# A change to a kernel

A Trainium2 kernel in raw Bass. Each change is traced through the code before it is run; then its result is given, and at the end why.

## The inputs

From the reference program:

~~~python
kernel_name = 'mk_seq_postln_d1_jaxref_r4_234f24'
~~~

The reference program's inputs, by name, type and shape:

~~~text
L0_attn_x: float32 [8, 512, 256]
L0_attn_Wq: float32 [256, 256]
L0_attn_Wk: float32 [256, 256]
L0_attn_Wv: float32 [256, 512]
L0_attn_Wg: float32 [256, 512]
L0_attn_Wo: float32 [512, 256]
L0_attn_gn_weight: float32 [128]
L0_ffn_w_gate: int32 [768, 256]
L0_ffn_w_up: int32 [768, 256]
L0_ffn_w_down: int32 [256, 768]
~~~

## The kernel

This version passes the check below. Parts that the changes do not touch are left out, as marked.

~~~python
from contextlib import ExitStack
import numpy as np
import concourse.bass as bass
from concourse import mybir
F32 = mybir.dt.float32
F32R = mybir.dt.float32r
I32 = mybir.dt.int32
ALU = mybir.AluOpType
ACT = mybir.ActivationFunctionType
P = 128
D = 256
KD = D // P
H = 4
DK = 64
DV = 128
V = H * DV
HID = 768
HB = HID // P
SEQ = 512
TS = SEQ // P
EPS = 1e-5
ROPE_BASE = 10000.0
SCALE = float(np.float32(1.0 / 127.0))
X1T_LAG, DOWN_LAG = 3, 6
WARM_UP, FILL = 2, 1
FFN_LAG = 4
def rope_tables():
# ... lines 28 to 35 left out
    full = full.reshape(TS, P, 2, 2 * H, DK // 2).transpose(1, 0, 2, 3, 4)
    return np.ascontiguousarray(full.astype(f32))
def build_block(nc, xT, x, w_proj, w_o, gn, w_ffn, rope, out):
# ... lines 39 to 45 stand in the diff
            return ctx.enter_context(nc.sbuf_tensor(name, shape, dt))
        def bank(name):
# ... lines 48 to 51 left out
        NFP = 6
# ... lines 53 to 57 left out
        ident = sb("ident", [P, P])
        v_sb = sb("v_sb", [P, 2, V])
# ... lines 60 to 75 left out
        ones = sb("ones", [P, P])
        xT_hi = sb("xT_hi", [P, 2, KD, 2 * P], F32R)
        xT_lo = sb("xT_lo", [P, 2, KD, 2 * P], F32R)
        qk = sb("qk", [P, 2, 512])
        qkT = sb("qkT", [P, 4, P])
        k_hi, k_lo = sb("k_hi", [P, 256], F32R), sb("k_lo", [P, 256], F32R)
        attn = sb("attn", [P, H, P])
# ... lines 83 to 85 left out
        x1 = sb("x1", [P, 4, D])
# ... lines 87 to 94 left out
        wide_rows = sb("wide_rows", [P, NFP])
# ... lines 96 to 109 left out
        z2 = wo_raw[:, 0:2, :]
        act_g, h_full, x2, x1_late = (
            wf_int[:, c * 512:(c + n) * 512].bitcast(F32).rearrange("p (r n) -> p r n", r=rings)
            for c, n, rings in ((0, 1, 2), (1, 1, 2), (2, 1, 2), (3, 2, 4)))
# ... lines 114 to 124 left out
        b_rows = [bank("b_rows0"), bank("b_rows1")]
        b_turn = bank("b_turn")
        b_head = [bank("b_head0"), bank("b_head1")]
        b_state = bank("b_state")
        b_ffn = [bank("b_ffn0"), bank("b_ffn1")]
# ... lines 130 to 139 left out
        low_squared, wide_summed, wide_known = sem("low_squared"), sem("wide_summed"), sem("wide_known")
        xT_high, xT_split = sem("xT_high"), sem("xT_split")
        qk_done, v_done, g_done = sem("qk_done"), sem("v_done"), sem("g_done")
        rot_parts, rotated = sem("rot_parts"), sem("rotated")
        qkT_done, qkT_kept = sem("qkT_done"), sem("qkT_kept")
        v_copied, g_gated = sem("v_copied"), sem("g_gated")
        kv_high, kv_split = sem("kv_high"), sem("kv_split")
        scores_done, masked = sem("scores_done"), sem("masked")
        o_done, state_done = sem("o_done"), sem("state_done")
        state_kept = sem("state_kept")
        squared, ms_ready, rms_ready, y_ready = sem("squared"), sem("ms_ready"), sem("rms_ready"), sem("y_ready")
        yT_done, yT_high, yT_split = sem("yT_done"), sem("yT_high"), sem("yT_split")
        wo_done, z1_ready, z1_stats, z1_moments = sem("wo_done"), sem("z1_ready"), sem("z1_stats"), sem("z1_moments")
        z1_var, z1_rstd, x1_ready = sem("z1_var"), sem("z1_rstd"), sem("x1_ready")
        x1T_done, x1T_high, x1T_split = sem("x1T_done"), sem("x1T_high"), sem("x1T_split")
# ... lines 155 to 157 left out
        h_ready = [sem(f"h_ready{j}") for j in range(3)]
        h_high = [sem(f"h_high{j}") for j in range(3)]
        h_split = [sem(f"h_split{j}") for j in range(3)]
        down_done, z2_ready, z2_stats, z2_moments = sem("down_done"), sem("z2_ready"), sem("z2_stats"), sem("z2_moments")
# ... lines 162 to 169 left out
        def exists(n, lo=0):
            return not isinstance(n, int) or lo <= n < NT
        def is_slot(s, n):
# ... lines 173 to 190 stand in the diff
            with eng.Fori(FIRST_LOOP, NSEQ - 1) as q:
                for t in range(TS):
                    slot(TS * q + t, q, t, True)
            for s in range(NT - TS, NT):
                slot(s, s // TS, s % TS, s + 2 < NT)
            drain()
        def back(q, t, lag):
            d = t - lag
            return q + d // TS, d % TS
        block = ctx.enter_context(nc.Block())
        @block.sync
        def _(sp):
# ... lines 203 to 230 left out
            def slot(s, q, t):
# ... lines 232 to 237 left out
                m = s - 3
                if t % 2 == 0 and exists(m) and (not isinstance(s, int) or m + 4 < NT):
# ... lines 240 to 248 stand in the diff
                for s in range(NT, LAST):
                    slot(s, s // TS, s % TS)
                for r in range(2):
                    sp.wait_ge(stored[r], 16 * (NT // 2))
            walk_and_drain(sp, lambda s, q, t, ahead: slot(s, q, t), drain)
        @block.tensor
        def _(pe):
            def wait_bank(s, k, stages):
                n, banks = len(stages), 2 if len(stages) == len(row_stages) else 1
                for d in range(banks, 6 * n, banks):
                    back_slots, stage = divmod(k - d, n)
                    lag, read = stages[stage]
                    m = s + back_slots - lag
# ... lines 262 to 269 stand in the diff
                    (sh, sl), (mh, ml) = stat[i], mov[i]
                    passes = [(sh, mh), (sh, ml), (sl, mh)]
                    passes = [p for p in passes if p[0] is not None and p[1] is not None]
                    for j, (a, b) in enumerate(passes):
                        mm = pe.matmul(dst, a, b, start=(i == 0 and j == 0 and not begun),
                                       stop=(i == n - 1 and j == len(passes) - 1 and not more),
# ... lines 276 to 287 stand in the diff
                    return
                ring, at = (t // 2) % 2, (t % 2) * P
                stat = [(xT_hi[:, ring, k, at:at + P], xT_lo[:, ring, k, at:at + P]) for k in range(KD)]
# ... lines 291 to 305 stand in the diff
                        pe.matmul(dst[:], stat[k][0], mov[k][0], start=k == 0, stop=False, skip_group_check=True)
                        pe.matmul(dst[:], stat[k][1], mov[k][0], start=False, stop=False, skip_group_check=True)
                        pe.wait_ge(wp_split, KD * c + k + 1)
                        mm = pe.matmul(dst[:], stat[k][0], mov[k][1], start=False, stop=k == KD - 1,
                                       skip_group_check=True)
                else:
                    mm = split_product(dst[:], stat, mov)
                mm.then_inc(done, 1)
            def recall_and_score(s, q, t):
                n, (qn, tn) = s - 1, back(q, t, 1)
                if exists(n):
# ... lines 317 to 320 left out
                    if tn > 0:
                        pe.wait_ge(state_kept, states_to(qn, tn - 1))
# ... lines 323 to 325 left out
                    for h in range(H):
# ... lines 327 to 342 stand in the diff
                if not exists(n):
                    return
                pe.wait_ge(masked, n + 1)
                pe.wait_ge(v_copied, n + 1)
                for h in range(H):
                    mm = pe.matmul(o_of(h), attn[:, h, :], v_sb[:, tn % 2, h * DV:(h + 1) * DV],
# ... lines 349 to 355 stand in the diff
                    pe.wait_ge(kv_split, states_to(qn, tn))
                    for pr in range(2):
                        cols, vals = slice(pr * P, (pr + 1) * P), slice(pr * 256, (pr + 1) * 256)
                        mm = split_product(b_state[:, vals], [(k_hi[:, cols], k_lo[:, cols])],
# ... lines 360 to 373 stand in the diff
            def gate_up_block(s, q, t, j, wide):
                if not ffn_slot(s):
                    return
# ... lines 377 to 383 stand in the diff
                    pe.wait_ge(h_ready[j + 1], f)
                mov = [(x1T_hi[:, ring, k, :], x1T_lo[:, ring, k, :]) for k in range(KD)]
                for kind in range(2):
                    stat = [(gate_up(wf_hi, k, kind, hb), gate_up(wf_lo, k, kind, hb) if wide else None)
                            for k in range(KD)]
                    mm = split_product(dst[:, kind * 256:(kind + 1) * 256], stat, mov)
                mm.then_inc(ffn_done[j], 1)
            def attention_out(s, q, t):
                n = s - 2
                if exists(n):
# ... lines 394 to 513 stand in the diff
                rest(False)
# ... lines 515 to 517 left out
        def _(act):
            def split_xT(s, q, t):
                ring, at = t // 2, (t % 2) * P
                act.wait_ge(xT_in[ring], 16 * (q + 1))
                if exists(s - 4):
                    act.wait_ge(g_done, s - 3)
                act.copy(xT_hi[:, ring, :, at:at + P], xT_raw[:, ring, :, at:at + P]).then_inc(xT_high, 1)
            def keep_qk(s, q, t):
                n = s - 1
# ... lines 527 to 533 stand in the diff
                if exists(n):
                    act.wait_ge(x1_ready, n + 1)
                    if is_slot(s, FFN_LAG):
                        act.wait_ge(low_squared, NFP - 2)
                    if exists(n - 4):
                        act.wait_ge(z2_ready, n - 3)
                    act.copy(x1_late[:, tn, :], x1[:, tn, :]).then_inc(x1_kept, 1)
            def copy_v(s, q, t):
                if exists(s):
                    act.wait_ge(v_done, s + 1)
# ... lines 544 to 550 stand in the diff
                    act.wait_ge(v_copied, s + 1)
                    if exists(s - 1):
                        act.wait_ge(state_done, states_to(*back(q, t, 1)))
                    act.copy(k_hi[:], qk[:, t % 2, 256:512])
                    act.copy(v_hi[:], v_sb[:, t % 2]).then_inc(kv_high, 1)
            def split_x1T(s, q, t):
                n = s - X1T_LAG
                if exists(n):
                    ring, at = ((t - 3) // 2) % 2, ((t - 3) % 2) * P
                    act.wait_ge(x1T_done, n + 1)
# ... lines 561 to 567 stand in the diff
                    if exists(s - 2):
                        act.wait_ge(y_ready, s - 1)
                    act.activation(g_sb[:, t % 2], g_bank(s, t)[:], ACT.Silu).then_inc(g_gated, 1)
            def split_y(s, q, t):
                n = s - 2
                if exists(n):
                    act.wait_ge(yT_done, n + 1)
                    if exists(n - 1):
                        act.wait_ge(wo_done, n)
                    act.copy(yT_hi[:], b_turn[:]).then_inc(yT_high, 1)
# ... lines 578 to 607 left out
            def split_h(s, t, j):
                if not ffn_slot(s):
                    return
                hb, u, f = 3 * (t % 2) + j, (3 * t + j) % 2, s - FFN_LAG
                act.wait_ge(h_ready[j], f + 1)
                if exists(f - 4):
                    act.wait_ge(down_done, f - 2 if t % 2 == 0 else f - 3)
                act.copy(h_hi[:, ((t - FFN_LAG) // 2) % 2, hb], h_full[:, u]).then_inc(h_high[j], 1)
            def split_ffn(c):
                act.wait_ge(wf_in[c], 16)
                act.copy(wf_hi[:, ffn_kept(c)], wf_int[:, ffn_part(c)]).then_inc(wf_high, 1)
            def sum_low_ffn(c):
                act.wait_ge(wf_split, c + 1)
                act.activation(wf_int[:, ffn_part(c)].bitcast(F32), wf_lo[:, ffn_kept(c)].bitcast(F32), ACT.Square,
                               accum_out=wide_rows[:, c:c + 1]).then_inc(low_squared, 1)
# ... lines 623 to 625 left out
            split_xT(1, 0, 1)
            for c in range(3):
                for k in range(KD):
# ... lines 629 to 703 stand in the diff
            def split_w_proj(c, k):
                dve.wait_ge(wp_high, KD * c + k + 1)
# ... lines 706 to 709 left out
            def split_ffn(c):
                part, kept = ffn_part(c), ffn_kept(c)
                dve.wait_ge(wf_high, c + 1)
                dve.tensor_tensor(wf_lo[:, kept], wf_int[:, part], wf_hi[:, kept].bitcast(F32),
                                  ALU.subtract).then_inc(wf_split, 1)
            def split_wo():
                dve.wait_ge(wo_scaled, 1)
                dve.tensor_copy(wo_hi[:], wo_raw[:]).then_inc(wo_high, 1)
                dve.wait_ge(wo_high, 1)
# ... lines 719 to 725 stand in the diff
            def moments_2(n, tn, waited=False):
                if exists(n):
                    if not waited:
# ... lines 729 to 739 stand in the diff
                        dve.wait_ge(rotated, s)
                    both = rope_sb[:, t, 0].unsqueeze(2).broadcast_to((P, 2 * H, 2, DK // 2))
                    dve.tensor_tensor(halves(rot_c[:]), halves(row_bank(t, 0)[:]), both, ALU.mult)
            def rotate_sin(s, q, t):
                if exists(s):
# ... lines 745 to 747 left out
                    last.then_inc(rot_parts, 1)
# ... lines 749 to 754 stand in the diff
                    for e, sign in ((0, ALU.subtract), (1, ALU.add)):
                        last = dve.tensor_tensor(halves(qk[:, t % 2])[:, :, e], halves(rot_c[:])[:, :, e],
                                                 halves(rot_s[:])[:, :, e], sign)
                    last.then_inc(rotated, 1)
            def hidden(s, t, j):
                if not ffn_slot(s):
# ... lines 761 to 766 stand in the diff
                    dve.wait_ge(h_split[j + 1], f)
                dve.tensor_tensor(h_full[:, u], b_ffn[u][:, 256:512], act_g[:, u], ALU.mult).then_inc(h_ready[j], 1)
            def norm_1(s, q, t):
# ... lines 770 to 799 left out
            def split_x1T(s, q, t):
                n = s - X1T_LAG
                if exists(n):
# ... lines 803 to 809 stand in the diff
                if exists(n):
                    dve.wait_ge(yT_high, n + 1)
                    dve.tensor_tensor(yT_lo[:], b_turn[:], yT_hi[:].bitcast(F32), ALU.subtract).then_inc(yT_split, 1)
            def gated_output(s, q, t):
# ... lines 814 to 834 left out
            def moments_1(n, waited=False):
                if exists(n):
                    if not waited:
                        dve.wait_ge(z1_stats, n + 1)
                    dve.bn_aggr(mv1[:], st1[:]).then_inc(z1_moments, 1)
            def residual_2(s, q, t):
                n, tn = s - DOWN_LAG, back(q, t, DOWN_LAG)[1]
                if exists(n):
                    dve.wait_ge(down_done, n + 1)
# ... lines 844 to 952 stand in the diff
            walk_and_drain(dve, lambda s, q, t, ahead: slot(s, q, t), drain)
        @block.gpsimd
        def _(pool):
# ... lines 956 to 966 left out
            def split_xT(s, q, t):
                ring, at = t // 2, (t % 2) * P
                pool.wait_ge(xT_high, s + 1)
                pool.tensor_tensor(xT_lo[:, ring, :, at:at + P], xT_raw[:, ring, :, at:at + P],
                                   xT_hi[:, ring, :, at:at + P].bitcast(F32), ALU.subtract).then_inc(xT_split, 1)
            def split_h(s, t, j):
                if not ffn_slot(s):
                    return
                u, hb = (3 * t + j) % 2, 3 * (t % 2) + j
                ring = ((t - FFN_LAG) // 2) % 2
                pool.wait_ge(h_high[j], s - FFN_LAG + 1)
                pool.tensor_tensor(h_lo[:, ring, hb], h_full[:, u], h_hi[:, ring, hb].bitcast(F32),
                                   ALU.subtract).then_inc(h_split[j], 1)
            def split_kv(s, q, t):
                if exists(s) and t < TS - 1:
                    pool.wait_ge(kv_high, states_to(q, t))
                    pool.tensor_tensor(k_lo[:], qk[:, t % 2, 256:512], k_hi[:].bitcast(F32), ALU.subtract)
                    pool.tensor_tensor(v_lo[:], v_sb[:, t % 2], v_hi[:].bitcast(F32), ALU.subtract).then_inc(kv_split, 1)
# ... lines 985 to 999 left out
            def inv_std_1(s, q, t):
                inv_std(s - 2, z1_moments, z1_var, z1_rstd, mv1[:], ve1[:], rs1[:])
            def inv_std_2(s, q, t):
                r = back(q, t, DOWN_LAG + 1)[1] % 2
                inv_std(s - DOWN_LAG - 1, z2_moments, z2_var, z2_rstd, mv2[:, r], ve2[:, r], rs2[:, r])
            def scale_wo():
# ... lines 1006 to 1008 left out
                pool.tensor_tensor(flat, flat, gn_sb[:, 0:1].broadcast_to((P, H * D)), ALU.mult).then_inc(wo_scaled, 1)
# ... lines 1010 to 1055 stand in the diff
    import concourse.bacc as bacc
# ... lines 1057 to 1080 left out
~~~

## The check

Each version is built for the chip and then run in the instruction-level simulator with its race detector on. The run must end, and the outputs must be finite and agree with the reference within bounds. A version can fail by a data race, a semaphore race, a deadlock, NaN or inf, wrong values, a read of memory that it has not written, or a refusal by the build. The simulator fills memory that was never written with NaN and refuses most reads of bytes that still belong to an earlier tile.

## Change 1, to the kernel above

~~~diff
--- before.py
+++ after.py
@@ -39,7 +39,7 @@
     tokens = x.shape[0]
     NT = tokens // P
     NSEQ = NT // TS
-    LAST = NT + DOWN_LAG + 1
+    LAST = NT + DOWN_LAG + 2
     FIRST_LOOP = 2
     with ExitStack() as ctx:
         def sb(name, shape, dt=F32):
@@ -173,18 +173,24 @@
             return isinstance(s, int) and s == n
         def ffn_slot(s):
             return not isinstance(s, int) or FFN_LAG <= s < NT + FFN_LAG
-        def sparse(s):
-            return isinstance(s, int) and 0 <= s < FFN_LAG
         def states_to(q, t):
             return 3 * q + min(t + 1, TS - 1)
         def row_bank(t, k):
             return b_rows[(5 * t + k) % 2]
         def without_down(s):
-            return isinstance(s, int) and s < DOWN_LAG
+            return isinstance(s, int) and s <= DOWN_LAG
+        def v_bank(s, t):
+            return b_ffn[1] if is_slot(s, 0) else row_bank(t, 1 if without_down(s) else 2)
+        def g_bank(s, t):
+            return b_ffn[0] if is_slot(s, 0) else row_bank(t, 3)
         def wo_bank(s, t):
-            return row_bank(t, 4 if without_down(s) else 3)
-        def g_bank(s, t):
-            return b_ffn[0] if is_slot(s, 0) else row_bank(t, 2)
+            return b_rows[1] if is_slot(s, NT) else b_rows[0] if is_slot(s, NT + 1) else row_bank(t, 4)
+        def down_bank(s, t):
+            if isinstance(s, int) and s >= NT - 1:
+                return b_rows[(1, 0, 1, 0, 1, 0, 1)[s - NT + 1]]
+            return row_bank(t + 1, 1)
+        def x1_bank(s, t):
+            return b_state if isinstance(s, int) and s >= NT else b_ffn[(3 * t) % 2]
         def walk_and_drain(eng, slot, drain):
             for s in range(FIRST_LOOP * TS):
                 slot(s, s // TS, s % TS, s + 2 < NT)
@@ -240,9 +246,9 @@
                     qm, tm = back(q, t, 3)
                     sp.wait_ge(z1_ready, m + 1)
                     load_x(2 * qm + tm // 2 + 2, tm // 2)
-                n = s - DOWN_LAG - 1
-                if exists(n):
-                    tn = back(q, t, DOWN_LAG + 1)[1]
+                n = s - DOWN_LAG - 2
+                if exists(n):
+                    tn = back(q, t, DOWN_LAG + 2)[1]
                     sp.wait_ge(x2_ready, n + 1)
                     sp.dma_start(out[bass.ds(n * P, P), :], x2[:, tn % 2, :]).then_inc(stored[tn % 2], 16)
             def drain():
@@ -262,8 +268,8 @@
                     if exists(m):
                         pe.wait_ge(read, m + 1)
                         return
-            row_stages = [(0, rot_parts), (0, v_copied), (0, g_gated), (2, z1_ready), (DOWN_LAG, z2_ready)]
-            turn_stages = [(1, qkT_kept), (X1T_LAG, x1T_split), (2, yT_split)]
+            row_stages = [(0, rot_parts), (DOWN_LAG + 1, z2_ready), (0, v_copied), (0, g_gated), (2, z1_ready)]
+            turn_stages = [(2, yT_split), (0, qkT_kept)]
             def split_product(dst, stat, mov, begun=False, more=False):
                 n = len(stat)
                 for i in range(n):
@@ -276,12 +282,11 @@
                                    skip_group_check=begun or more)
                 return mm
             def turn_qk(s, q, t):
-                n, tn = s - 1, back(q, t, 1)[1]
-                if exists(n):
-                    pe.wait_ge(rotated, n + 1)
-                    wait_bank(s, 0, turn_stages)
+                if exists(s):
+                    pe.wait_ge(rotated, s + 1)
+                    wait_bank(s, 1, turn_stages)
                     for b in range(4):
-                        mm = pe.transpose(b_turn[:, b * P:(b + 1) * P], qk[:, tn % 2, b * P:(b + 1) * P], ident[:])
+                        mm = pe.transpose(b_turn[:, b * P:(b + 1) * P], qk[:, t % 2, b * P:(b + 1) * P], ident[:])
                     mm.then_inc(qkT_done, 1)
             def project(s, q, t, c, done):
                 if not exists(s):
@@ -291,15 +296,20 @@
                 mov = [(wp_hi[:, c, k, :], wp_lo[:, c, k, :]) for k in range(KD)]
                 if c == 0:
                     pe.wait_ge(xT_split, s + 1)
-                if is_slot(s, 1) and c == 1:
-                    pe.wait_ge(rot_parts, 1)
-                elif without_down(s - 1) and c == 0 and exists(s - 1):
-                    pe.wait_ge(v_copied, s)
-                elif without_down(s - 1) and c == 1 and exists(s - 3):
-                    pe.wait_ge(z1_ready, s - 2)
-                elif not is_slot(s, 0):
-                    wait_bank(s, c, row_stages)
-                dst = g_bank(s, t) if c == 2 else row_bank(t, c)
+                if is_slot(s, 0):
+                    pass
+                elif without_down(s):
+                    if c == 0 and s > 1:
+                        pe.wait_ge(g_gated, s)
+                    if c == 1 and exists(s - 3):
+                        pe.wait_ge(z1_ready, s - 2)
+                    elif c == 1:
+                        pe.wait_ge(rot_parts, s)
+                    if c == 2:
+                        pe.wait_ge(v_copied, s + 1)
+                else:
+                    wait_bank(s, (0, 2, 3)[c], row_stages)
+                dst = (row_bank(t, 0), v_bank(s, t), g_bank(s, t))[c]
                 if is_slot(s, 0):
                     for k in range(KD):
                         pe.wait_ge(wp_high, KD * c + k + 1)
@@ -327,16 +337,18 @@
                         mm = pe.matmul(scores_of(h), qkT[half(h), 2 + h // 2], qkT[half(h), h // 2],
                                        start=(tn == 0 and h < 2), stop=True, skip_group_check=True)
                     mm.then_inc(scores_done, 1)
-            def turn_x1(s, q, t, free=None):
+            def turn_x1(s, q, t):
                 n, tn = s - X1T_LAG, back(q, t, X1T_LAG)[1]
                 if exists(n):
                     pe.wait_ge(x1_ready, n + 1)
-                    if free:
-                        pe.wait_ge(*free)
-                    else:
-                        wait_bank(s, 1, turn_stages)
+                    if isinstance(s, int) and s >= NT:
+                        pe.wait_ge(state_kept, 3 * NSEQ)
+                        pe.wait_ge(x1T_split, n)
+                    elif ffn_slot(s - 1):
+                        pe.wait_ge(h_ready[1], s - FFN_LAG)
+                    dst = x1_bank(s, t)
                     for k in range(KD):
-                        mm = pe.transpose(b_turn[:, k * P:(k + 1) * P], x1[:, tn, k * P:(k + 1) * P], ident[:])
+                        mm = pe.transpose(dst[:, k * P:(k + 1) * P], x1[:, tn, k * P:(k + 1) * P], ident[:])
                     mm.then_inc(x1T_done, 1)
             def retain(s, q, t):
                 n, (qn, tn) = s - 1, back(q, t, 1)
@@ -349,7 +361,7 @@
                                    start=False, stop=True, skip_group_check=True)
                 mm.then_inc(o_done, 1)
             def update_state(s, q, t):
-                n, (qn, tn) = s - 1, back(q, t, 1)
+                n, (qn, tn) = s - 2, back(q, t, 2)
                 if exists(n) and tn < TS - 1:
                     if tn == 0 and exists(n - 2):
                         pe.wait_ge(state_kept, states_to(qn, tn) - 1)
@@ -360,14 +372,11 @@
                                            [(v_hi[:, vals], v_lo[:, vals])], begun=(tn > 0 or pr > 0),
                                            more=(tn < TS - 2))
                     mm.then_inc(state_done, 1)
-            def turn_y(s, q, t, free=None):
+            def turn_y(s, q, t):
                 n = s - 2
                 if exists(n):
                     pe.wait_ge(y_ready, n + 1)
-                    if free:
-                        pe.wait_ge(*free)
-                    else:
-                        wait_bank(s, 2, turn_stages)
+                    wait_bank(s, 0, turn_stages)
                     for h in range(H):
                         mm = pe.transpose(b_turn[:, h * P:(h + 1) * P], y[:, h * P:(h + 1) * P], ident[:])
                     mm.then_inc(yT_done, 1)
@@ -377,7 +386,7 @@
                 f, ring = s - FFN_LAG, ((t - FFN_LAG) // 2) % 2
                 hb, dst = 3 * (t % 2) + j, b_ffn[(3 * t + j) % 2]
                 if j == 0:
-                    pe.wait_ge(x1T_split, s - 2 if t % 2 == 0 else s - 3)
+                    pe.wait_ge(x1T_split, min(s - 2, NT) if isinstance(s, int) else s - 2)
                 if j == 2:
                     pe.wait_ge(h_ready[0], f + 1)
                 elif exists(f - 1):
@@ -394,120 +403,120 @@
                     pe.wait_ge(yT_split, n + 1)
                     if is_slot(s, 2):
                         pe.wait_ge(wo_split, 1)
-                    wait_bank(s, 4 if without_down(s) else 3, row_stages)
+                    if without_down(s):
+                        pe.wait_ge(rot_parts, s + 1)
+                    elif is_slot(s, NT) or is_slot(s, NT + 1):
+                        pe.wait_ge(z2_ready, s - DOWN_LAG)
+                    else:
+                        wait_bank(s, 4, row_stages)
                     stat = [(yT_hi[:, h * P:(h + 1) * P], yT_lo[:, h * P:(h + 1) * P]) for h in range(H)]
                     mov = [(wo_hi[:, h, :], wo_lo[:, h, :]) for h in range(H)]
                     split_product(wo_bank(s, t)[:, 0:D], stat, mov).then_inc(wo_done, 1)
-            def down(s, q, t, wide, parts=(0, 1, 2)):
+            def down(s, q, t, wide, parts=(0, 1, 2), free=None):
                 n = s - DOWN_LAG
                 if not exists(n):
                     return
                 ring, at = ((t - DOWN_LAG) // 2) % 2, (t % 2) * P
                 if 0 in parts:
-                    wait_bank(s, 4, row_stages)
+                    if free:
+                        pe.wait_ge(*free)
+                    else:
+                        wait_bank(s + 1, 1, row_stages)
                 for j in parts:
                     pe.wait_ge(h_split[j], s - FFN_LAG if t % 2 == 0 else s - FFN_LAG - 1)
                     stat = [(h_hi[:, ring, hb, at:at + P], h_lo[:, ring, hb, at:at + P]) for hb in (j, 3 + j)]
                     mov = [(down_w(wf_hi, hb), down_w(wf_lo, hb) if wide else None) for hb in (j, 3 + j)]
-                    mm = split_product(row_bank(t, 4)[:, 0:D], stat, mov, j > 0, j < 2)
+                    mm = split_product(down_bank(s, t)[:, 0:D], stat, mov, j > 0, j < 2)
                 if 2 in parts:
                     mm.then_inc(down_done, 1)
             def sum_wide():
                 pe.wait_ge(low_squared, NFP)
-                pe.matmul(b_ffn[0][:, 0:NFP], ones[:], wide_rows[:], start=True, stop=True).then_inc(wide_summed, 1)
+                pe.wait_ge(x1T_split, 1)
+                pe.matmul(b_ffn[1][:, 0:NFP], ones[:], wide_rows[:], start=True, stop=True).then_inc(wide_summed, 1)
             def warm(n):
                 for _ in range(n):
-                    pe.matmul(b_ffn[1][:], ones[:], attn[:].rearrange("p a b -> p (a b)"), start=True, stop=True)
-            def first_half(s, q, t, wide):
-                if not is_slot(s, 1):
-                    turn_qk(s, q, t)
+                    pe.matmul(b_state[:], ones[:], attn[:].rearrange("p a b -> p (a b)"), start=True, stop=True)
+            def to_projections(s, q, t, wide):
+                q1, t1 = q, t - 1
                 project(s, q, t, 0, qk_done)
                 if is_slot(s, 1):
-                    turn_qk(s, q, t)
-                gate_up_block(s - 1, q, t - 1, 2, wide)
+                    turn_qk(0, 0, 0)
+                update_state(s, q, t)
+                gate_up_block(s - 1, q1, t1, 1, wide)
+                down(s - 1, q1, t1, wide)
                 project(s, q, t, 1, v_done)
                 if is_slot(s, 0):
                     warm(FILL)
+                gate_up_block(s - 1, q1, t1, 2, wide)
                 recall_and_score(s, q, t)
-                if not is_slot(s, X1T_LAG):
-                    turn_x1(s, q, t)
-                project(s, q, t, 2, g_done)
-                if is_slot(s, X1T_LAG):
-                    turn_x1(s, q, t)
-                if is_slot(s, 2):
-                    turn_y(s, q, t)
-                retain(s, q, t)
+                turn_x1(s, q, t)
+                turn_y(s, q, t)
                 if is_slot(s, FFN_LAG):
                     sum_wide()
-                if not is_slot(s, 2):
-                    turn_y(s, q, t)
-                update_state(s, q, t)
-            def second_half(s, q, t, wide):
+                project(s, q, t, 2, g_done)
+            def to_outputs(s, q, t):
+                attention_out(s, q, t)
+                retain(s, q, t)
+                if not is_slot(s, 0):
+                    turn_qk(s, q, t)
+            def slot(s, q, t, wide):
+                to_projections(s, q, t, wide)
                 gate_up_block(s, q, t, 0, wide)
-                gate_up_block(s, q, t, 1, wide)
-                attention_out(s, q, t)
-                down(s, q, t, wide)
-            def slot(s, q, t, wide):
-                first_half(s, q, t, wide)
-                second_half(s, q, t, wide)
-            def last_slot(wide):
-                s, q, t = NT - 1, NSEQ - 1, TS - 1
-                first_half(s, q, t, wide)
-                gate_up_block(s, q, t, 0, wide)
-                turn_qk(NT, NSEQ, 0)
-                attention_out(s, q, t)
-                gate_up_block(s, q, t, 1, wide)
-                down(s, q, t, wide, (0,))
-                recall_and_score(NT, NSEQ, 0)
-                down(s, q, t, wide, (1, 2))
-                turn_y(NT, NSEQ, 0, free=(qkT_kept, NT))
-                retain(NT, NSEQ, 0)
+                to_outputs(s, q, t)
             def drain(wide):
                 q = NSEQ
                 at = lambda t: (NT + t, q, t)
+                update_state(*at(0))
+                gate_up_block(*at(-1), 1, wide)
+                down(*at(-1), wide, free=(z1_ready, NT - 2))
                 gate_up_block(*at(-1), 2, wide)
-                turn_x1(*at(0), free=(yT_split, NT - 1))
-                down(*at(0), wide, (0, 1))
+                recall_and_score(*at(0))
+                turn_x1(*at(0))
+                turn_y(*at(0))
+                down(*at(0), wide, (0, 1), free=(g_gated, NT))
+                retain(*at(0))
+                gate_up_block(*at(0), 0, wide)
                 attention_out(*at(0))
                 down(*at(0), wide, (2,))
-                gate_up_block(*at(0), 0, wide)
-                turn_y(*at(1), free=(x1T_split, NT - 2))
                 gate_up_block(*at(0), 1, wide)
+                gate_up_block(*at(0), 2, wide)
+                turn_y(*at(1))
+                gate_up_block(*at(1), 0, wide)
+                gate_up_block(*at(1), 1, wide)
                 attention_out(*at(1))
-                gate_up_block(*at(0), 2, wide)
-                turn_x1(*at(1), free=(yT_split, NT))
-                gate_up_block(*at(1), 0, wide)
-                down(*at(1), wide)
-                gate_up_block(*at(1), 1, wide)
-                turn_x1(*at(2), free=(x1T_split, NT - 1))
+                turn_x1(*at(1))
                 gate_up_block(*at(1), 2, wide)
-                down(*at(2), wide, (0,))
+                down(*at(1), wide, free=(z1_ready, NT - 1))
+                turn_x1(*at(2))
+                down(*at(2), wide, free=(z1_ready, NT))
                 gate_up_block(*at(2), 0, wide)
                 gate_up_block(*at(2), 1, wide)
-                down(*at(2), wide, (1,))
+                down(*at(3), wide, (0,), free=(z2_ready, NT - 4))
                 gate_up_block(*at(2), 2, wide)
-                down(*at(2), wide, (2,))
+                down(*at(3), wide, (1,))
                 for j in range(3):
                     gate_up_block(*at(3), j, wide)
-                for t in (3, 4, 5):
-                    down(*at(t), wide)
+                down(*at(3), wide, (2,))
+                down(*at(4), wide, (0, 1), free=(z2_ready, NT - 3))
+                down(*at(5), wide, (0, 1), free=(z2_ready, NT - 2))
+                down(*at(4), wide, (2,))
+                down(*at(5), wide, (2,))
             def rest(wide):
-                second_half(FFN_LAG, FFN_LAG // TS, FFN_LAG % TS, wide)
+                gate_up_block(FFN_LAG, FFN_LAG // TS, FFN_LAG % TS, 0, wide)
                 for s in range(FFN_LAG + 1, FIRST_LOOP * TS):
                     slot(s, s // TS, s % TS, wide)
                 with pe.Fori(FIRST_LOOP, NSEQ - 1) as q:
                     for t in range(TS):
                         slot(TS * q + t, q, t, wide)
-                for s in range(NT - TS, NT - 1):
+                for s in range(NT - TS, NT):
                     slot(s, s // TS, s % TS, wide)
-                last_slot(wide)
                 drain(wide)
             pe.wait_ge(filled, 1)
             warm(WARM_UP)
             pe.wait_ge(consts, 1)
-            for s in range(FFN_LAG):
-                slot(s, s // TS, s % TS, False)
-            first_half(FFN_LAG, FFN_LAG // TS, FFN_LAG % TS, False)
+            for s in range(FFN_LAG + 1):
+                to_projections(s, s // TS, s % TS, False)
+                to_outputs(s, s // TS, s % TS)
             pe.wait_ge(wide_known, 2)
             some_wide = pe.value_load(wide_flag[0:1, 0:1])
             with pe.If(some_wide == 0):
@@ -527,7 +536,7 @@
                 if exists(n):
                     act.wait_ge(qkT_done, n + 1)
                     if exists(n - 1):
-                        act.wait_ge(o_done, n)
+                        act.wait_ge(scores_done, n)
                     act.copy(qkT[:], b_turn[:].rearrange("p (b n) -> p b n", b=4)).then_inc(qkT_kept, 1)
             def keep_x1(s, q, t):
                 n, tn = s - 4, back(q, t, 4)[1]
@@ -544,7 +553,7 @@
                     if exists(s - 2):
                         act.wait_ge(o_done, s - 1)
                         act.wait_ge(kv_split, states_to(*back(q, t, 2)))
-                    act.copy(v_sb[:, t % 2], row_bank(t, 1)[:]).then_inc(v_copied, 1)
+                    act.copy(v_sb[:, t % 2], v_bank(s, t)[:]).then_inc(v_copied, 1)
             def split_kv(s, q, t):
                 if exists(s) and t < TS - 1:
                     act.wait_ge(rotated, s + 1)
@@ -561,7 +570,7 @@
                     if exists(n - 4):
                         act.wait_ge(ffn_done[2], n - 2 if (t - 3) % 2 == 0 else n - 3)
                     act.copy(x1T_hi[:, ring, :, at:at + P],
-                             b_turn[:, 0:KD * P].rearrange("p (k n) -> p k n", k=KD)).then_inc(x1T_high, 1)
+                             x1_bank(s, t)[:, 0:KD * P].rearrange("p (k n) -> p k n", k=KD)).then_inc(x1T_high, 1)
             def gate_v(s, q, t):
                 if exists(s):
                     act.wait_ge(g_done, s + 1)
@@ -629,75 +638,78 @@
                     act.wait_ge(wp_in[KD * c + k], 16)
                     act.copy(wp_hi[:, c, k], wp_raw[:, c, k]).then_inc(wp_high, 1)
             def slot(s, q, t, ahead):
+                if is_slot(s, 0):
+                    copy_v(s, q, t)
+                    gate_v(s, q, t)
+                    split_xT(s + 2, *back(q, t, -2))
+                    return
+                mean_squares(s - 1, *back(q, t, 1))
                 keep_qk(s, q, t)
-                if sparse(s - 1):
-                    split_kv(s - 1, *back(q, t, 1))
-                gate(s - 1, t - 1, 2)
+                if is_slot(s, FFN_LAG + 1):
+                    gate(s - 1, t - 1, 0)
+                keep_state(s - 1, *back(q, t, 1))
+                gate(s - 1, t - 1, 1)
+                split_h(s - 1, t - 1, 0)
+                if is_slot(s, FFN_LAG):
+                    for c in range(2, NFP):
+                        sum_low_ffn(c)
+                keep_x1(s, q, t)
+                split_h(s - 1, t - 1, 1)
+                split_kv(s - 1, *back(q, t, 1))
                 if ahead:
                     split_xT(s + 2, *back(q, t, -2))
-                keep_x1(s, q, t)
                 copy_v(s, q, t)
-                if is_slot(s, 1) or is_slot(s, 2) or is_slot(s, 3):
-                    split_ffn((0, 1, 4)[s - 1])
-                split_h(s - 1, t - 1, 2)
+                if is_slot(s, 1):
+                    split_ffn(0)
+                gate(s - 1, t - 1, 2)
                 split_x1T(s, q, t)
-                if is_slot(s, FFN_LAG):
-                    sum_low_ffn(4)
-                    sum_low_ffn(5)
-                gate_v(s, q, t)
                 split_y(s, q, t)
                 if is_slot(s, 2) or is_slot(s, 3):
-                    split_ffn(2 if s == 2 else 5)
-                mean_squares(s, q, t)
-                keep_state(s, q, t)
-                if is_slot(s, 2):
-                    split_ffn(3)
-                    sum_low_ffn(0)
-                if is_slot(s, 3):
-                    for c in range(1, 4):
-                        sum_low_ffn(c)
-                gate(s, t, 0)
-                if is_slot(s, NT - 1):
-                    keep_qk(NT, NSEQ, 0)
-                    split_h(s, t, 0)
-                    gate(s, t, 1)
-                else:
-                    gate(s, t, 1)
-                    split_h(s, t, 0)
-                split_h(s, t, 1)
-                if is_slot(s, NT - 1):
-                    split_y(NT, NSEQ, 0)
-                if not sparse(s):
-                    split_kv(s, q, t)
+                    split_ffn(2 * s - 2)
+                split_h(s - 1, t - 1, 2)
+                gate_v(s, q, t)
+                if is_slot(s, 1) or is_slot(s, 2) or is_slot(s, 3):
+                    split_ffn(2 * s - 1)
+                if is_slot(s, 2) or is_slot(s, 3):
+                    sum_low_ffn(s - 2)
+                if not is_slot(s, FFN_LAG):
+                    gate(s, t, 0)
             def drain():
                 at = lambda t: (NT + t, NSEQ, t)
-                mean_squares(*at(0))
+                mean_squares(*at(-1))
+                keep_qk(*at(0))
+                keep_state(*at(-1))
+                gate(NT - 1, -1, 1)
+                split_h(NT - 1, -1, 0)
+                keep_x1(*at(0))
+                split_h(NT - 1, -1, 1)
                 gate(NT - 1, -1, 2)
                 split_x1T(*at(0))
+                split_y(*at(0))
                 split_h(NT - 1, -1, 2)
-                keep_x1(*at(0))
+                keep_x1(*at(1))
+                mean_squares(*at(0))
                 gate(NT, 0, 0)
-                split_y(*at(1))
                 split_h(NT, 0, 0)
                 gate(NT, 0, 1)
-                keep_x1(*at(1))
+                gate(NT, 0, 2)
                 split_h(NT, 0, 1)
-                gate(NT, 0, 2)
-                split_x1T(*at(1))
+                split_y(*at(1))
                 split_h(NT, 0, 2)
                 gate(NT + 1, 1, 0)
                 split_h(NT + 1, 1, 0)
                 gate(NT + 1, 1, 1)
-                split_x1T(*at(2))
+                split_x1T(*at(1))
                 split_h(NT + 1, 1, 1)
+                keep_x1(*at(2))
                 gate(NT + 1, 1, 2)
                 split_h(NT + 1, 1, 2)
-                keep_x1(*at(2))
+                split_x1T(*at(2))
+                keep_x1(*at(3))
                 for t in (2, 3):
                     for j in range(3):
                         gate(NT + t, t, j)
                         split_h(NT + t, t, j)
-                    keep_x1(*at(t + 1))
             walk_and_drain(act, slot, drain)
         @block.vector
         def _(dve):
@@ -719,7 +731,7 @@
                 dve.tensor_tensor(wo_lo[:], wo_raw[:], wo_hi[:].bitcast(F32), ALU.subtract).then_inc(wo_split, 1)
             def tell_wide():
                 dve.wait_ge(wide_summed, 1)
-                dve.tensor_scalar(wide_rows[:], b_ffn[0][:, 0:NFP], 0.0, None, ALU.not_equal, ALU.add,
+                dve.tensor_scalar(wide_rows[:], b_ffn[1][:, 0:NFP], 0.0, None, ALU.not_equal, ALU.add,
                                   accum_out=wide_parts[:]).then_inc(wide_known, 1)
                 dve.wait_ge(wide_known, 1)
                 dve.tensor_copy(wide_flag[:], wide_parts[:]).then_inc(wide_known, 1)
@@ -729,11 +741,8 @@
                         dve.wait_ge(z2_stats, n + 1)
                     dve.bn_aggr(mv2[:, tn % 2], st2[:, tn % 2]).then_inc(z2_moments, 1)
             def rotate_cos(s, q, t):
-                n7 = s - DOWN_LAG - 1
                 if exists(s):
                     dve.wait_ge(qk_done, s + 1)
-                    if exists(n7):
-                        dve.wait_ge(z2_stats, n7 + 1)
                     if isinstance(s, int) and s < TS:
                         dve.wait_ge(rope_in[s], 16)
                     if exists(s - 1):
@@ -749,6 +758,8 @@
             def rotate(s, q, t):
                 if exists(s):
                     dve.wait_ge(rot_parts, s + 1)
+                    if exists(s - DOWN_LAG - 1):
+                        dve.wait_ge(z2_stats, s - DOWN_LAG)
                     if exists(s - 2):
                         dve.wait_ge(qkT_done, s - 1)
                         dve.wait_ge(kv_split, states_to(*back(q, t, 2)))
@@ -761,6 +772,8 @@
                     return
                 u, f = (3 * t + j) % 2, s - FFN_LAG
                 dve.wait_ge(silu_done[j], f + 1)
+                if j == 0 and ffn_slot(s) and not (isinstance(s, int) and s >= NT):
+                    dve.wait_ge(z1_stats, s - 1)
                 if j == 2:
                     dve.wait_ge(h_split[0], f + 1)
                 elif exists(f - 1):
@@ -803,7 +816,7 @@
                     ring, at = ((t - 3) // 2) % 2, ((t - 3) % 2) * P
                     dve.wait_ge(x1T_high, n + 1)
                     dve.tensor_tensor(x1T_lo[:, ring, :, at:at + P],
-                                      b_turn[:, 0:KD * P].rearrange("p (k n) -> p k n", k=KD),
+                                      x1_bank(s, t)[:, 0:KD * P].rearrange("p (k n) -> p k n", k=KD),
                                       x1T_hi[:, ring, :, at:at + P].bitcast(F32), ALU.subtract).then_inc(x1T_split, 1)
             def split_y(s, q, t):
                 n = s - 2
@@ -844,109 +857,96 @@
                     dve.wait_ge(x1_kept, n + 1)
                     if exists(n - 2):
                         dve.wait_ge(x2_ready, n - 1)
-                    if exists(s - 2):
-                        dve.wait_ge(z1_stats, s - 1)
-                    dve.scalar_tensor_tensor(z2[:, tn % 2], row_bank(t, 4)[:, 0:D], SCALE * SCALE, x1_late[:, tn, :],
+                    dve.scalar_tensor_tensor(z2[:, tn % 2], down_bank(s, t)[:, 0:D], SCALE * SCALE, x1_late[:, tn, :],
                                              ALU.mult, ALU.add).then_inc(z2_ready, 1)
             def stats_2(s, q, t):
                 n, tn = s - DOWN_LAG, back(q, t, DOWN_LAG)[1]
                 if exists(n):
                     dve.wait_ge(z2_ready, n + 1)
                     dve.bn_stats(st2[:, tn % 2], z2[:, tn % 2]).then_inc(z2_stats, 1)
-            def early(s):
-                return isinstance(s, int) and 1 <= s < FFN_LAG
             for c in range(3):
                 for k in range(KD):
                     split_w_proj(c, k)
             def slot(s, q, t):
-                n2, n6, (q7, t7) = s - 2, s - DOWN_LAG, back(q, t, DOWN_LAG + 1)
-                if early(s - 1):
-                    gated_output(s - 1, *back(q, t, 1))
+                before = (s - 1, *back(q, t, 1))
+                norm_2(*before)
+                norm_1(s, q, t)
+                if is_slot(s, FFN_LAG + 1):
+                    hidden(s - 1, t - 1, 0)
                 rotate_cos(s, q, t)
-                moments_2(n6 - 1, t7, waited=True)
                 rotate_sin(s, q, t)
+                gated_output(*before)
+                hidden(s - 1, t - 1, 1)
+                residual_2(*before)
+                stats_2(*before)
+                rotate(s, q, t)
+                moments_2(s - DOWN_LAG - 1, back(q, t, DOWN_LAG + 1)[1], waited=True)
                 hidden(s - 1, t - 1, 2)
-                norm_1(s, q, t)
-                norm_2(s, q, t)
                 mask(s, q, t)
-                rotate(s, q, t)
                 if is_slot(s, 1):
+                    split_wo()
                     split_ffn(0)
-                    split_wo()
-                if is_slot(s, 2):
-                    split_ffn(1)
                 split_x1T(s, q, t)
-                if is_slot(s, 3):
-                    split_ffn(3)
-                    split_ffn(4)
+                split_y(s, q, t)
+                if is_slot(s, 2) or is_slot(s, 3):
+                    split_ffn(2 * s - 3)
+                    split_ffn(2 * s - 2)
                 if is_slot(s, FFN_LAG):
                     tell_wide()
-                split_y(s, q, t)
-                if is_slot(s, 2):
-                    split_ffn(2)
+                residual_1(s, q, t)
                 if is_slot(s, 3):
                     split_ffn(5)
-                if is_slot(s, NT - 1):
+                if not is_slot(s, FFN_LAG):
                     hidden(s, t, 0)
-                    gated_output(s, q, t)
-                    residual_1(s, q, t)
-                    moments_1(n2)
-                    hidden(s, t, 1)
-                    mask(NT, NSEQ, 0)
-                    residual_2(s, q, t)
-                    stats_2(s, q, t)
-                    norm_1(NT, NSEQ, 0)
-                    split_y(NT, NSEQ, 0)
-                    return
-                else:
-                    hidden(s, t, 0)
-                    hidden(s, t, 1)
-                    residual_1(s, q, t)
-                    if not early(s):
-                        gated_output(s, q, t)
-                residual_2(s, q, t)
-                moments_1(n2, waited=exists(n6))
-                stats_2(s, q, t)
+                moments_1(s - 2, waited=ffn_slot(s) and not is_slot(s, FFN_LAG))
             def drain():
                 at = lambda t: (NT + t, NSEQ, t)
                 def sum_2(t):
                     residual_2(*at(t))
                     stats_2(*at(t))
                     moments_2(NT + t - DOWN_LAG, back(NSEQ, t, DOWN_LAG)[1])
-                moments_2(NT - DOWN_LAG - 1, back(NSEQ, 0, DOWN_LAG + 1)[1])
+                norm_2(*at(-1))
+                norm_1(*at(0))
+                gated_output(*at(-1))
+                hidden(NT - 1, -1, 1)
+                sum_2(-1)
                 hidden(NT - 1, -1, 2)
+                mask(*at(0))
+                split_x1T(*at(0))
+                split_y(*at(0))
                 norm_2(*at(0))
-                split_x1T(*at(0))
+                hidden(NT, 0, 0)
+                residual_1(*at(0))
                 gated_output(*at(0))
-                residual_1(*at(0))
+                hidden(NT, 0, 1)
+                hidden(NT, 0, 2)
+                residual_2(*at(0))
+                split_y(*at(1))
                 moments_1(NT - 2)
-                sum_2(0)
-                hidden(NT, 0, 0)
-                split_y(*at(1))
+                stats_2(*at(0))
+                hidden(NT + 1, 1, 0)
+                moments_2(NT - DOWN_LAG, back(NSEQ, 0, DOWN_LAG)[1])
                 norm_1(*at(1))
-                hidden(NT, 0, 1)
-                norm_2(*at(1))
+                hidden(NT + 1, 1, 1)
                 residual_1(*at(1))
                 moments_1(NT - 1)
-                hidden(NT, 0, 2)
                 split_x1T(*at(1))
-                hidden(NT + 1, 1, 0)
+                norm_2(*at(1))
+                hidden(NT + 1, 1, 2)
                 norm_1(*at(2))
                 sum_2(1)
-                hidden(NT + 1, 1, 1)
                 split_x1T(*at(2))
+                sum_2(2)
                 norm_2(*at(2))
-                hidden(NT + 1, 1, 2)
+                hidden(NT + 2, 2, 0)
+                hidden(NT + 2, 2, 1)
+                norm_2(*at(3))
+                hidden(NT + 2, 2, 2)
                 for j in range(3):
-                    hidden(NT + 2, 2, j)
-                sum_2(2)
-                hidden(NT + 3, 3, 0)
-                norm_2(*at(3))
-                hidden(NT + 3, 3, 1)
-                hidden(NT + 3, 3, 2)
+                    hidden(NT + 3, 3, j)
                 sum_2(3)
+                sum_2(4)
                 norm_2(*at(4))
-                sum_2(4)
                 sum_2(5)
                 norm_2(*at(5))
                 norm_2(*at(6))
@@ -1010,46 +1010,43 @@
             split_xT(0, 0, 0)
             split_xT(1, 0, 1)
             def slot(s, q, t, ahead):
-                inv_std_2(s, q, t)
-                if sparse(s - 1):
-                    split_kv(s - 1, *back(q, t, 1))
+                before = (s - 1, *back(q, t, 1))
+                inv_std_1(*before)
+                rms_norm(*before)
+                split_h(s - 1, t - 1, 0)
+                split_h(s - 1, t - 1, 1)
+                split_kv(*before)
                 if ahead:
                     split_xT(s + 2, *back(q, t, -2))
                 if is_slot(s, 0):
                     scale_wo()
+                inv_std_2(s, q, t)
                 split_h(s - 1, t - 1, 2)
-                rms_norm(s, q, t)
-                split_h(s, t, 0)
-                if is_slot(s, NT - 1):
-                    inv_std_1(s, q, t)
-                split_h(s, t, 1)
-                if not sparse(s):
-                    split_kv(s, q, t)
-                if not is_slot(s, NT - 1):
-                    inv_std_1(s, q, t)
             def drain():
                 at = lambda t: (NT + t, NSEQ, t)
+                inv_std_1(*at(-1))
+                rms_norm(*at(-1))
+                split_h(NT - 1, -1, 0)
+                split_h(NT - 1, -1, 1)
                 inv_std_2(*at(0))
+                split_h(NT - 1, -1, 2)
                 rms_norm(*at(0))
-                split_h(NT - 1, -1, 2)
-                inv_std_1(*at(0))
-                inv_std_2(*at(1))
                 split_h(NT, 0, 0)
                 split_h(NT, 0, 1)
+                split_h(NT, 0, 2)
+                inv_std_1(*at(0))
+                split_h(NT + 1, 1, 0)
+                inv_std_2(*at(1))
+                split_h(NT + 1, 1, 1)
                 inv_std_1(*at(1))
-                split_h(NT, 0, 2)
-                split_h(NT + 1, 1, 0)
+                split_h(NT + 1, 1, 2)
                 inv_std_2(*at(2))
-                split_h(NT + 1, 1, 1)
-                split_h(NT + 1, 1, 2)
-                for j in range(3):
-                    split_h(NT + 2, 2, j)
                 inv_std_2(*at(3))
-                for j in range(3):
-                    split_h(NT + 3, 3, j)
-                inv_std_2(*at(4))
-                inv_std_2(*at(5))
-                inv_std_2(*at(6))
+                for t in (2, 3):
+                    for j in range(3):
+                        split_h(NT + t, t, j)
+                for t in (4, 5, 6):
+                    inv_std_2(*at(t))
             walk_and_drain(pool, slot, drain)
 def kernel(L0_attn_x, L0_attn_Wq, L0_attn_Wk, L0_attn_Wv, L0_attn_Wg, L0_attn_Wo, L0_attn_gn_weight,
            L0_ffn_w_gate, L0_ffn_w_up, L0_ffn_w_down):
~~~

### Trace

1. The diff, hunk by hunk.
   - Setup: `LAST` grows by 1, `sparse` goes, `without_down` now includes slot 6. New or redefined `v_bank`, `g_bank`, `wo_bank`, `down_bank` and `x1_bank` pick among `b_rows`, `b_ffn`, `b_state`.
   - Sync: the store lag moves from 7 to 8 slots.
   - PE stages: `row_stages` becomes rot, down, v, g, wo; `turn_stages` becomes y, qk.
   - PE helpers: `turn_qk` works on tile s, `update_state` on s-2, `project` and `attention_out` get new waits, and `turn_x1` leaves `b_turn`.
   - `gate_up_block` j=0: the `x1T_split` count changes.
   - `down`, `sum_wide` (now `b_ffn[1]`) and `warm` (now `b_state`) move banks; the PE slot and drain orders are rewritten.
   - ACT: `keep_qk` waits `scores_done`; `copy_v` and `split_x1T` read the new banks; slot and drain are reordered.
   - DVE: `tell_wide`, `rotate`, `hidden`, `split_x1T`, `residual_2` change waits or banks; slot and drain are reordered.
   - Pool: slot and drain are reordered.

2. Row banks, early slots. Is every bank drained before reuse?
   - Slot 0 puts q/k in `b_rows[0]`, v in `b_ffn[1]`, g in `b_ffn[0]`.
   - Slot 1 puts q/k in `b_rows[1]` (unused) and v in `b_rows[0]`, after `pe.wait_ge(rot_parts, s)` with s=1; g follows v after `v_copied` 2.
   - Slot 2: q/k goes to `b_rows[0]` after `g_gated` 2; v goes to `b_rows[1]` after `rot_parts` 2; wo goes to `b_rows[0]` after `rot_parts` 3.
   - Slot 3: v goes to bank (15+1)%2=0 after `z1_ready` 1, the reader of slot 2's wo. Closed.

3. Row banks, steady state. At slot 7, t=3, k=0 uses bank 1 and `wait_bank(7, 0, ...)` steps back two stages to `g_gated` with m=6, whose bank was 13%2=1. The down call passes s=6, so `wait_bank(s + 1, 1, row_stages)` waits `z1_ready` with m=4, the wo of slot 6 in bank 0. `down_bank(6, 2)` is `row_bank(3, 1)`, bank 0. k=2 waits `rot_parts` 8. The order of PE calls, q/k, down, v, g, wo, matches the stage order. Closed.

4. `b_turn`. `turn_y(s)` steps back to `qkT_kept` with m=s-1, and `turn_qk(s)` to `yT_split` with m=s-2. These are the two users, in issue order. In slot 1, `turn_qk(0, 0, 0)` finds no predecessor, and none exists. Closed.

5. `qkT`, `v_sb` and state. `keep_qk` replaces `o_done` by `scores_done`; the printed retain matmul reads `attn` and `v_sb`, not `qkT`. The recall lines are left out. The Trainium skill (TensorE page) states that matmuls start and complete in program order, so a score increment covers PE reads issued before it. `copy_v` still waits for `o_done` s-1. `split_kv(s-1)` waits for state s-2, which `update_state(s)` issues early in slot s. Closed on the printed lines.

6. `b_ffn` and `x1_bank` in steady state. `turn_x1(s)` writes `b_ffn[(3t)%2]`, and j=0 of the same slot writes the same bank. Is the transposed x1 read before that? `turn_x1(s)` handles n=s-3; the split of n raises `x1T_split` to s-2, and the j=0 wait is `s - 2`. At s=4 that is 2, with tiles 0 and 1 transposed in slots 3 and 4. At s=5 it is 3, and `turn_x1(5)` for n=2 has been issued earlier in `to_projections`. Every slot up to NT-1 calls `turn_x1` before j=0, so the wait can be met there.

7. The same wait in the drain. The line is `pe.wait_ge(x1T_split, min(s - 2, NT) if isinstance(s, int) else s - 2)`. The removed line used s-3 for odd t. The drain values are:
   - `at(0)`, s=NT: count NT-2. `turn_x1(*at(0))` has n=NT-3 and is issued earlier, so its split brings the count to NT-2. Satisfied.
   - `at(1)`, s=NT+1: count min(NT-1, NT) = NT-1, which needs the split of n=NT-2.

   Which call transposes n=NT-2? With n = s-3 it is `turn_x1(*at(1))`. The printed PE order is `turn_y(*at(1))`, `gate_up_block(*at(1), 0, wide)`, `gate_up_block(*at(1), 1, wide)`, `attention_out(*at(1))`, `turn_x1(*at(1))`. The wait for NT-1 stands three calls ahead of its only source.

8. Can another path raise `x1T_split` to NT-1? The printed increment is in DVE `split_x1T`, once per existing n, after `dve.wait_ge(x1T_high, n + 1)`. ACT raises `x1T_high` after `act.wait_ge(x1T_done, n + 1)`, and `x1T_done` comes from `turn_x1`. For n=NT-2 this is `x1T_done` ≥ NT-1. Before the blocked call PE has transposed n=0..NT-3, giving NT-2. The DVE drain's `split_x1T(*at(0))` likewise gives NT-2, and `split_x1T(*at(1))` cannot begin. No second source appears.

   With NT=12 as an example, slot 13 waits for 11; tiles 0..9 give 10; tile 10 is transposed only after the wait.

9. Does the call return before its wait? `ffn_slot(NT+1)` requires s < NT+4, so it proceeds; j=0 takes the waiting branch. `s` is a Python integer in the drain, so the `min` form applies. In-order PE waits hold `turn_x1(*at(1))` back for ever. The loop is PE wait, DVE split, ACT copy, PE transpose. Found: a cycle.

10. The remaining drain and scratch places.
    - `turn_x1(*at(0))` into `b_state` waits `state_kept` 3·NSEQ, after `update_state(*at(0))` issued the last state.
    - `sum_wide` writes `b_ffn[1]` after `x1T_split` 1, the reader of slot 3's transpose there.
    - `warm` in `b_state` is issued on PE well ahead of the first state, which starts its group anew.
    - `down(*at(0))` uses `b_rows[0]`, waiting `g_gated` NT, the last g reader.

    None of these shows a fault that comes earlier.

11. Weighing. The new banks up to the drain close on printed waits. The raised `x1T_split` count at slot NT+1 cannot be met on any schedule, since its producer is queued behind it on PE. The forecast is a hang in the drain; an unordered access hidden in left-out lines is only a remote alternative.

Verdict before the run: it deadlocks (chance of passing: 4 in 100).

### Result

The version deadlocked.

~~~text
DeadlockException: Deadlock detected!
simulate(): machine quiescent with 17 timeline(s) still parked — deadlock:
  core 0 I-1989: parked on SemWait { wait: SyncWait { sync_type: semaphore, id: 168, ant_name: Some("x1T_split"), wait_mode: sem_ge_imm, wait_value: Some(31), wait_reg: None }, receive_overhead_ns: 12 }
  core 0 I-211: parked on SemWait { wait: SyncWait { sync_type: semaphore, id: 191, ant_name: Some("x2_ready"), wait_mode: sem_ge_imm, wait_value: Some(27), wait_reg: None }, receive_overhead_ns: 0 }
  core 0 I-5025: parked on SemWait { wait: SyncWait { sync_type: semaphore, id: 170, ant_name: Some("ffn_done0"), wait_mode: sem_ge_imm, wait_value: Some(30), wait_reg: None }, receive_overhead_ns: 4 }
  core 0 I-5978: parked on SemWait { wait: SyncWait { sync_type: semaphore, id: 173, ant_name: Some("silu_done0"), wait_mode: sem_ge_imm, wait_value: Some(30), wait_reg: None }, receive_overhead_ns: 11 }
  core 0 I-6482: parked on SemWait { wait: SyncWait { sync_type: semaphore, id: 179, ant_name: Some("h_high0"), wait_mode: sem_ge_imm, wait_value: Some(30), wait_reg: None }, receive_overhead_ns: 35 }
[cut]
~~~

## Trying a fix

Step 7 found it. With NT=32, PE's parked wait for `x1T_split` 31 is its NT-1 at slot NT+1. The waits of 30 on `ffn_done0`, `silu_done0` and `h_high0` are f+1 for that slot's block 0, and `x2_ready` 27 is the store behind them. The list is cut.

~~~diff
--- before.py
+++ after.py
@@ -387,5 +387,5 @@
                 hb, dst = 3 * (t % 2) + j, b_ffn[(3 * t + j) % 2]
                 if j == 0:
-                    pe.wait_ge(x1T_split, min(s - 2, NT) if isinstance(s, int) else s - 2)
+                    pe.wait_ge(x1T_split, s - 3 if isinstance(s, int) and s > NT and t % 2 else s - 2)
                 if j == 2:
                     pe.wait_ge(h_ready[0], f + 1)
~~~

Slot NT+1 reads tiles NT-4 and NT-3, so NT-2 suffices; slots NT+2 and NT+3 still wait for NT. From slot NT on the transposes use `b_state`, so the higher count guards no `b_ffn` bank there. Moving `turn_x1(*at(1))` forward would likely stall, since `norm_1(*at(1))` follows `hidden(NT + 1, 1, 0)` on DVE. The later drain order closes on the printed waits. The remaining risk is a race or stall that the hang hid. Chance of passing: 80 in 100.

The patched version passed the check.

The pass confirms that the lower count at slot NT+1 removes the cycle and that the drain behind it completes in the simulator (not run on a chip). It cures the fault, adds no order and gives up only the change's higher count at slot NT+1. "The later drain order closes on the printed waits" claims too much: the bodies of `norm_1` and `norm_2` are left out. The rejected move of `turn_x1(*at(1))` was not tested.

## Why change 1 failed

A wait cannot be met by work queued behind it on the same engine; the rule comes from the code. Before the change, the odd-slot count s-3 and a drain that issued `turn_x1(*at(1))` ahead of `gate_up_block(*at(1), 0, wide)` kept these lines safe. A chip would hang likewise on this unsatisfiable wait, which the Trainium skill on hangs lists as a usual cause (not run).

The trace in hindsight. The trace's forecast of a hang was right. Steps 7 to 9 decided it: the count at slot NT+1, its only producer and the PE order. Step 5 left the recall lines open because they are left out, and the deadlock does not bear on them. The deadlock settles the cycle, while the bank reasoning in steps 2 to 4, 6 and 10 gains support from the patched version's simulator run.

To carry over. When the order of calls or a semaphore count changes, compute the count for each slot, the drain slots included. Then follow the last increment that it needs back through the engines: any work on that chain that runs on the waiting engine must stand before the wait in its queue.
